# A change to a kernel

A Trainium2 kernel in raw Bass. Each change is traced through the code before it is run; then its result is given, and at the end why.

## The inputs

From the reference program:

~~~python
kernel_name = 'mk_gnn_resnorm_d1_gnn_r32_ecaa13'
_drawn_inputs = setup_inputs
def setup_inputs(seed: int=0):
    np.random.seed(seed)
    _w = jnp.asarray
    def _rec_inputs():
        import jax
        import jax.numpy as jnp
        _gk = jax.random.key(seed)
        x = -7.329e-05 + 0.9999 * jax.random.normal(jax.random.fold_in(_gk, 1), (50000, 512), jnp.float32)
        _s = jax.random.randint(jax.random.fold_in(_gk, 2), (12500,), 0, 50000, jnp.int32)
        _d = jax.random.randint(jax.random.fold_in(_gk, 3), (12500,), 0, 50000, jnp.int32)
        _loop = jnp.arange(50000, dtype=jnp.int32)
        src = jnp.concatenate([_s, _d, _loop])
        dst = jnp.concatenate([_d, _s, _loop])
        _o = jnp.argsort(dst, stable=True)
        src = src[_o]
        dst = dst[_o]
        return (x, src, dst)
    x, src, dst = _rec_inputs()
    def _L0_gnn_setup():
        import jax, jax.numpy as jnp
        import numpy as np
        N = 3125
        E = 25000
        D_IN = 512
        D_OUT = 512
        EPS = 1e-05
        key = jax.random.key(seed)
        k = jax.random.split(key, 7)
        x = jax.random.normal(k[0], (N, D_IN), dtype=jnp.float32)
        edge_index = jax.random.randint(k[1], (2, E), 0, N, dtype=jnp.int64)
        W_l = jax.random.normal(k[2], (D_OUT, D_IN), dtype=jnp.float32) * 0.02
        b_l = jnp.zeros((D_OUT,), dtype=jnp.float32)
        W_r = jax.random.normal(k[3], (D_OUT, D_IN), dtype=jnp.float32) * 0.02
        gamma = jnp.ones((D_OUT,), dtype=jnp.float32)
        beta = jnp.zeros((D_OUT,), dtype=jnp.float32)
        return {'x': x, 'edge_index': edge_index, 'W_l': W_l, 'b_l': b_l, 'W_r': W_r, 'gamma': gamma, 'beta': beta}
    _L0_gnn_all = _L0_gnn_setup()
    _L0_gnn_in = {k: v for k, v in _L0_gnn_all.items() if k in ('W_l', 'b_l', 'W_r', 'gamma', 'beta')}
    del _L0_gnn_all
    return {'x': x, 'src': src, 'dst': dst, 'L0_gnn_W_l': _L0_gnn_in['W_l'], 'L0_gnn_b_l': _L0_gnn_in['b_l'], 'L0_gnn_W_r': _L0_gnn_in['W_r'], 'L0_gnn_gamma': _L0_gnn_in['gamma'], 'L0_gnn_beta': _L0_gnn_in['beta']}
def setup_inputs(seed=0):
    import zlib
    import numpy as np
    out = dict(_drawn_inputs(seed))
    spreads = {'L0_gnn_b_l': (0.0, 0.1), 'L0_gnn_gamma': (1.0, 0.2), 'L0_gnn_beta': (0.0, 0.1)}
    factors = {}
    for name, (base, spread) in spreads.items():
        noise = np.random.default_rng([zlib.crc32(name.encode()), seed]).standard_normal(out[name].shape)
        drawn = base * np.exp(spread * noise) if base else spread * noise
        out[name] = jnp.asarray(drawn.astype(out[name].dtype))
    for name, factor in factors.items():
        out[name] = (out[name] * factor).astype(out[name].dtype)
    return out
~~~

## The kernel

This version passes the check below. Parts that the changes do not touch are left out, as marked.

~~~python
from contextlib import ExitStack
import concourse.bass as bass
from concourse import mybir
ALU = mybir.AluOpType
ACT = mybir.ActivationFunctionType
AX = mybir.AxisListType
F32 = mybir.dt.float32
F32R = mybir.dt.float32r
BF16 = mybir.dt.bfloat16
I32 = mybir.dt.int32
U32 = mybir.dt.uint32
P = 128
TG = 5
GR = TG * P
PW = 2 * P
WIN = 10
# ... lines 17 to 22 left out
BEHIND = 1
# ... lines 24 to 28 left out
NB2 = 9
# ... lines 30 to 33 left out
):
    N, D = x.shape
    E = src.shape[0]
    KC = D // P
    G = N // GR
    LAST = N - G * GR
    U = G
    TILES = -(-N // P)
    LAST_ROWS = N - (TILES - 1) * P
    EB = largest_divisor(E, P)
    NB = E // EB
    BP = largest_divisor(NB, P)
    BC = NB // BP
    HALF = WIN // 2 * U
    assert D == KC * P and KC * P == 512 and 0 < LAST <= P and N + 2 * P < EMPTY and HALF <= 512
    assert G % 2 == 0 and (G - FRONT) % 2 == 0 and WIN * EB >= PW and G > FRONT + 8 and FRONT == MIDDLE + 4 and NB2 < G - 2
# ... lines 50 to 52 left out
    h_dram = nc.dram_tensor("h_scratch", (N + 2 * P, D), F32).ap()
    def rows_in(g):
        return LAST if isinstance(g, int) and g == G else P
    def tiles_in(g):
        return 1 if isinstance(g, int) and g == G else TG
    def group_of(t, g):
        if isinstance(g, int) and g == G:
            return t[G * GR:N, :]
        return t[bass.ds(g * GR, GR), :].rearrange("(p t) f -> p t f", t=TG)
    def part_of(tile, g):
        return tile[0:LAST, 0, :] if isinstance(g, int) and g == G else tile
    def stored(g):
        return 8 * (g - g % 2) + 16
    with ExitStack() as ctx:
        def sem(name):
            return ctx.enter_context(nc.semaphore(name))
# ... lines 69 to 74 left out
        ones_ff = sb("ones_ff", [P, P], F32)
# ... lines 76 to 80 left out
        eps_c = sb("eps_c", [P, 1], F32)
        dump = sb("dump", [P, 2], F32)
# ... lines 83 to 92 left out
        h_out = s1("h_out", [P, 2, TG, D], F32)
# ... lines 94 to 118 left out
        before = s0("before", [BP, BC, U], BF16)
# ... lines 120 to 145 left out
        acc1 = sr("acc1", [P, TG, D], F32)
        acc2 = sr("acc2", [P, TG, D], F32)
        hs = sr("hs", [P, 2, TG, D], F32)
# ... lines 149 to 165 left out
        e_count = sg("e_count", [P, 1], F32)
        general.close()
        xn = sr("xn", [P, 2, D], F32)
        xf = sr("xf", [P, 2, 2, D], F32)
        xe = sr("xe", [P, D], F32)
        xe_hi = sr("xe_hi", [P, D], F32R)
        xe_lo = sr("xe_lo", [P, D], F32R)
        dd = sr("dd", [P, 2, D], F32)
        zz = sr("zz", [P, 2, 2, D], F32)
        spread = sr("spread", [P, PW], F32R)
        hot = sr("hot", [P, HOTS, P], BF16)
        hotx = sr("hotx", [P, WIN, P], BF16)
# ... lines 178 to 188 stand in the diff
        nm2 = s2("nm2", [P, 4, 8], F32)
        sd2 = s2("sd2", [P, 4, 8], F32)
        rs2 = s2("rs2", [P, 4, 8], F32)
        nr2 = s2("nr2", [P, 4, 8], F32)
        pd = [ps("pd0"), ps("pd1")]
        pe_, px, pz, psl, p6, p7 = (ps(n) for n in ("pe", "px", "pz", "psl", "p6", "p7"))
        banks = [(pe_, px), (pz, psl), (p6, p7)]
        spread_to, turned = (pe_, p6), (px, p7)
        z_to = (pz, px)
        turn = [pe_, px, pz, psl, *pd]
        inverse = [p7[:, 8 * r:8 * r + 8] for r in range(4)]
        s_wl_in, s_wr_in, s_src, s_dst, s_vec = (sem(n) for n in (
            "wl_loaded", "wr_loaded", "src_loaded", "dst_loaded", "vec_loaded"))
        s_pad, s_const, s_pool0 = sem("padding_set"), sem("constants_ready"), sem("pool_step")
        s_wc, s_wch, s_wcl, s_wlh, s_wll = (sem(n) for n in ("wc_summed", "wc_hi", "wc_lo", "wl_hi", "wl_lo"))
        s_pv, s_gv = sem("vector_step"), sem("general_vector_step")
        s_tot, s_base, s_before, s_first, s_pick = (sem(n) for n in (
            "blocks_counted", "blocks_summed", "blocks_before", "first_blocks", "picks_ready"))
        s_cast, s_parts, s_win, s_got = (sem(n) for n in ("parts_cast", "parts_ready", "windows_picked", "windows_copied"))
        s_slot0, s_rank, s_member, s_xrank = (sem(n) for n in (
            "slots_marked", "slots_ranked", "extras_marked", "extras_ranked"))
        s_cov, s_covs, s_flag, s_clear = (sem(n) for n in (
            "edges_covered", "cover_summed", "left_over_ready", "sums_cleared"))
        s_xt = [sem(f"xT_loaded{b}") for b in range(2)]
        s_xh, s_xlp, s_xld = sem("x_hi_ready"), sem("x_lo_by_pool"), sem("x_lo_by_vector")
        s_dm, s_ev = sem("h_summed"), sem("h_copied")
        s_st = [sem(f"h_stored{b}") for b in range(2)]
        s_hot, s_slot, s_ct, s_idx, s_wgt = (sem(n) for n in (
            "one_hots_built", "slots_filled", "slots_copied", "indices_ready", "weights_ready"))
        s_is = sem("index_steps")
        s_gn = [sem(f"rows_gathered{h}") for h in range(2)]
        s_gf = [sem(f"neighbours_gathered{h}") for h in range(2)]
        s_ge = sem("extras_gathered")
        s_go = sem("gather_allowed")
        s_t, s_xeh, s_xel, s_spread = (sem(n) for n in (
            "differences_begun", "extras_hi", "extras_lo", "spread_ready"))
        s_e, s_d, s_x, s_dh, s_dl, s_z, s_ze = (sem(n) for n in (
            "extras_spread", "differences_ready", "differences_transposed", "dT_hi_ready", "dT_lo_ready",
            "z_summed", "z_copied"))
        s_sc = [[sem(f"z_added{h}_{b}") for b in range(2)] for h in range(2)]
        s_sl = [sem(f"h_loaded{b}") for b in range(2)]
        s_sl_end = [sem(f"h_end_loaded{i}") for i in range(3)]
        s_a1, s_sq, s_a2 = sem("sums_taken"), sem("squares_ready"), sem("squares_taken")
        s_fz, s_fzd = sem("dump_cleared"), sem("dump_set")
        s_zero, s_zf, s_blk, s_sle, s_eq, s_er, s_sg, s_ss, s_sp, s_sa, s_scg = (sem(n) for n in (
            "zeros_ready", "general_sums_cleared", "block_free", "edges_loaded", "same_row_steps", "repeats_found",
            "sources_gathered", "sums_gathered", "block_summed", "sums_added", "sums_scattered"))
        s_ml, s_mc, s_mm, s_ms, s_mnext = (sem(n) for n in (
# ... lines 237 to 243 stand in the diff
        s_h2e = sem("h2_end_loaded")
        s_x2 = [sem(f"x2_loaded{i}") for i in range(NB2)]
        s_os = [sem(f"out_stored{i}") for i in range(NB2)]
        s_mul, s_add, s_y, s_nm, s_q2, s_sd, s_rs, s_oa, s_od, s_on = (sem(n) for n in (
            "scaled", "shifted", "y_ready", "mean_ready", "squares2_ready", "deviation_ready", "offset_ready",
            "normalised_by_act", "inverse_ready", "normalised_by_dve"))
        block = ctx.enter_context(nc.Block())
        def lo_by_dve(g):
            return KC * g - KC * MIDDLE + KC + 1
        def turns():
            return range(-EARLY, G + LAG + 1)
        later = [(g, t) for g in range(FRONT, G + 1) for t in range(tiles_in(g))]
# ... lines 256 to 259 left out
                return len(later)
            return TG * EARLY + (len(later) - HELD - TG * EARLY) * (u + 1) // (U - REACH)
        def tiles_at(u):
            return later[tiles_by(u - 1):tiles_by(u)]
        def lows(u, places):
            return lambda place: [g + 1 for i, (later_by, at) in enumerate(places) if at == place
                                  for n, (g, t) in enumerate(tiles_at(u - later_by)) if n == i and t == 2 and g < G]
        def pair_at(u):
            return u if 0 <= u < U else None
        def sums_of(g):
            return h_out[:, g % 2] if isinstance(g, int) and G - 2 <= g < G else hs[:, g % 2]
        def read_back(g):
# ... lines 272 to 277 stand in the diff
            return ((0, 2), (2, TG)) if k == G - 1 else ((0, tiles_in(k)),)
        def scales(k):
            return [(t, t + 1) for t in range(tiles_in(k))] if k < 2 or k >= G - 3 else [(0, tiles_in(k))]
        def scaled(k, t):
            return sum(len(scales(j)) for j in range(k)) + 1 + [a <= t < b for a, b in scales(k)].index(True)
        def means(k, t):
            return sum(tiles_in(j) if fine(j) else 1 for j in range(k)) + 1 + (t if fine(k) else 0)
        def by_vector(k):
            return k in (G - 2, G)
# ... lines 287 to 293 stand in the diff
        def _(sp):
            def load_xT(g):
                b = g % 2 if isinstance(g, int) else None
                sp.dma_start(raw[:, b, :, 0:LAST] if g == G else raw[:, b],
                             xT_part if g == G else xT_whole[g]).then_inc(s_xt[b], 16)
            load_xT(0)
            for s, w, m in ((s_wl_in, wT_l, 0), (s_wr_in, wT_r, 1)):
                sp.dma_start(w_raw[:, m], w.rearrange("(c p) f -> p c f", p=P)).then_inc(s, 16)
            sp.dma_start(src_i[:, :, 0:EB], src.rearrange("(c b p) -> b c p", b=BP, p=EB)).then_inc(s_src, 16)
            wide, lot = EB + 2, BP * EB
            def blocks(first, pattern):
                return bass.AP(dst.tensor, first * EB - 1, [*pattern, [1, wide]])
# ... lines 306 to 316 left out
            for h in range(2):
                sp.dma_start(h_dram[N + h * P:N + h * P + P, :], scale_b[:]).then_inc(s_fzd, 16)
            def after_group(g, b):
                if not isinstance(g, int) or g + 2 <= G:
                    sp.wait_ge(s_dm, TG * g + TG)
                    if isinstance(g, int) and g + 2 == G:
# ... lines 323 to 325 left out
                sp.wait_ge(s_ev, TG * g + tiles_in(g))
                sp.dma_start(group_of(h_dram, g), part_of(h_out[:, b], g)).then_inc(s_st[b], 16)
            for g in range(FRONT):
                after_group(g, g % 2)
            def load_sums(g):
                b = g % 2
                sp.wait_ge(s_st[b], stored(g))
                last = min(g + BEHIND, U - 1)
                for h in range(2):
                    for v in (last - 1, last):
                        sp.wait_ge(s_sc[h][v % 2], 16 * (v // 2) + 16)
                if G - 2 <= g < G:
                    sp.wait_ge(s_st[0], stored(G))
                    sp.wait_ge(s_st[1], stored(G - 1))
                elif g >= 2:
                    sp.wait_ge(s_a2, g - 1 if g < G else G - 3)
# ... lines 342 to 354 stand in the diff
                    load2_x(k)
            sp.wait_ge(s_flag, 1)
            with sp.If(sp.value_load(left_over[0:1, 0:1], min_val=0, max_val=1) > 0):
                with sp.Fori(0, (G - FRONT) // 2 - 1) as q:
                    for b in range(2):
                        after_group(2 * q + (FRONT + b), b)
                for g in range(G - 2, G + 1):
                    after_group(g, g % 2)
                sp.wait_ge(s_zero, 1)
                with sp.Fori(0, TILES - 1) as d:
                    sp.dma_start(sum_dram[bass.ds(d * P, P), :], e_sum[:]).then_inc(s_zf, 16)
                sp.dma_start(sum_dram[N - LAST_ROWS:N, :], e_sum[0:LAST_ROWS, :]).then_inc(s_zf, 16)
                sp.wait_ge(s_zf, 16 * TILES)
                sp.sem_inc(s_blk, 1)
# ... lines 369 to 377 left out
                def mean_tile(d, n):
# ... lines 379 to 383 left out
                    sp.sem_inc(s_mnext, 1)
# ... lines 385 to 389 left out
                sp.wait_ge(s_ev, TG * G + 1)
                def correct(g):
                    sp.dma_start(part_of(hs[:, 0], g), group_of(mean_dram, g)).then_inc(s_c[0], 16)
                    sp.dma_start(part_of(hs[:, 1], g), group_of(x, g)).then_inc(s_c[0], 16)
                    sp.dma_start(part_of(h_out[:, 0], g), group_of(h_dram, g)).then_inc(s_c[0], 16)
                    sp.wait_ge(s_c[6], TG * g + tiles_in(g))
                    sp.dma_start(group_of(h_dram, g), part_of(h_out[:, 0], g)).then_inc(s_c[7], 16)
                    sp.wait_ge(s_c[7], 16 * g + 16)
                    sp.sem_inc(s_mnext, 1)
                    sp.wait_ge(s_c[9], g + 1)
                    sp.sem_inc(s_mnext, 1)
                with sp.Fori(0, G) as g:
# ... lines 402 to 407 stand in the diff
                    for g, t in tiles_at(u):
                        if t == tiles_in(g) - 1:
# ... lines 410 to 416 stand in the diff
                        sp.wait_ge(s_ge, 16 * U)
# ... lines 418 to 424 stand in the diff
            load2(KEPT, NB2 - 1)
            sp.wait_ge(s_bnr, 1)
            load2(NB2 - 1, NB2)
            def store2(k):
                i = k % NB2
                for a, b in pieces(k):
                    if by_vector(k):
                        sp.wait_ge(s_on, 1 + (k == G) * TG + b - 1)
                    else:
                        sp.wait_ge(s_oa, by_act(k) - tiles_in(k) + b)
                    sp.dma_start(piece_of(out, k, a, b), piece(hb[i], k, a, b)).then_inc(s_os[i], 16)
            for k in range(G + 1):
                store2(k)
                if k + NB2 <= G:
# ... lines 439 to 445 stand in the diff
        @block.tensor
        def _(pe):
            def product(g, b, t):
                n, i = rows_in(g), (b + t) % 2
                cols = slice(t * P, t * P + n)
                if t == 0:
                    if isinstance(g, int) and g < MIDDLE:
                        pe.wait_ge(s_xlp, KC * g + KC if g > 0 else 1)
                    else:
                        pe.wait_ge(s_xld, lo_by_dve(g))
                if not isinstance(g, int) or TG * g + t >= 2:
                    pe.wait_ge(s_ev, TG * g + t - 1)
                for kc in range(KC):
                    if isinstance(g, int) and g == 0 and t == 0:
# ... lines 460 to 463 left out
                    pe.matmul(pd[i][0:n, :], hi, wc["hi"][:, kc, :], start=kc == 0, stop=False)
                    pe.matmul(pd[i][0:n, :], hi, wc["lo"][:, kc, :], start=False, stop=False)
                    last = pe.matmul(pd[i][0:n, :], lo, wc["hi"][:, kc, :], start=False, stop=kc == KC - 1)
                last.then_inc(s_dm, 1)
            def sum_blocks():
# ... lines 469 to 471 left out
                for s in range(1, BC):
                    last = pe.matmul(psl[0:BP, s:BC], ones_b[0:BP, 0:BP], tot_b[:, 0:BC - s], start=False, stop=s == BC - 1)
                last.then_inc(s_base, 1)
            def find_first():
                pe.wait_ge(s_before, 1)
                for c in range(BC):
                    last = pe.matmul(p6[:, 0:U], ones_b[0:BP, :], before[:, c, :], start=c == 0, stop=c == BC - 1)
                last.then_inc(s_first, 1)
            def pick_windows(a):
# ... lines 481 to 487 left out
                for j in range(2):
                    for c in range(BC):
                        last = pe.matmul(banks[a % 3][j][0:EB, 0:HALF], part_b[:, a, c, :],
                                         pick[:, c, j * WIN // 2:(j + 1) * WIN // 2, :].rearrange("p w u -> p (w u)"),
                                         start=c == 0, stop=c == BC - 1)
                    last.then_inc(s_win, 1)
            def half(t, j):
                return t[0:EB, j * WIN // 2:(j + 1) * WIN // 2, :].rearrange("p w u -> p (w u)")
            def rank_slots():
                pe.wait_ge(s_slot0, 1)
                pe.wait_ge(s_got, 14)
                for j in range(2):
                    last = pe.matmul(banks[0][j][0:EB, 0:HALF], tri[0:EB, 0:EB], half(b2["slot"], j), start=True, stop=True)
                last.then_inc(s_rank, 1)
            def rank_extras():
                pe.wait_ge(s_member, 1)
                for j in range(2):
                    pe.matmul(banks[1][j][0:EB, 0:HALF], tri[0:EB, 0:EB], half(b2["member"], j), start=True, stop=False)
                    last = pe.matmul(banks[1][j][0:EB, 0:HALF], ones_b[0:EB, 0:EB], half(b2["sofar"], j),
                                     start=False, stop=True)
                last.then_inc(s_xrank, 1)
            def sum_cover():
                pe.wait_ge(s_cov, 1)
                pe.matmul(p6[0:1, 0:1], cov[0:EB, 0:1], ones_ff[0:EB, 0:1], start=True, stop=False)
                pe.matmul(p6[0:1, 0:1], qs[0:BP, :], ones_ff[0:BP, 0:1], start=False, stop=True).then_inc(s_covs, 1)
# ... lines 513 to 520 left out
            for g in range(FRONT):
                for t in range(TG):
                    product(g, g % 2, t)
                    for step in between.get((g, t), ()):
                        step()
            def fill_slots(u):
# ... lines 527 to 532 left out
                for w in range(WIN):
                    last = pe.matmul(psl[:, 16:20], hotx[0:EB, w, :], valsx[0:EB, w, u, :], start=w == 0, stop=w == WIN - 1)
                last.then_inc(s_slot, 1)
# ... lines 536 to 544 left out
            def transpose_difference(u, h):
# ... lines 546 to 550 left out
                for kc in range(KC):
                    last = pe.transpose(turned[h][:, kc * P:(kc + 1) * P], dd[:, h, kc * P:(kc + 1) * P], ident[:])
                last.then_inc(s_x, 1)
            def times_wl(out_bank, n, h=0):
                for kc in range(KC):
# ... lines 556 to 558 left out
                    last = pe.matmul(out_bank[0:n, :], lo, wl["hi"][:, kc, :], start=False, stop=kc == KC - 1)
                return last
# ... lines 561 to 567 left out
            def sum_columns(m, acc, tiles):
                for t in tiles:
                    last = pe.matmul(pd[m][:], ones_ff[:], acc[:, t, :], start=t == 1, stop=t == 0)
                return last
            pe.wait_ge(s_flag, 1)
            with pe.If(pe.value_load(left_over[0:1, 0:1], min_val=0, max_val=1) > 0):
# ... lines 574 to 584 left out
                def correct(g, t):
# ... lines 586 to 588 left out
                    if t > 0 or not isinstance(g, int):
                        pe.wait_ge(s_c[4], TG * g + t)
                    for kc in range(KC):
                        last = pe.transpose(px[:, kc * P:kc * P + n], hs[0:n, 0, t, kc * P:(kc + 1) * P], ident[0:n, 0:n])
                    last.then_inc(s_c[2], 1)
                    pe.wait_ge(s_c[4], TG * g + t + 1)
                    if t > 0 or not isinstance(g, int):
                        pe.wait_ge(s_c[6], TG * g + t)
                    times_wl(pz, n).then_inc(s_c[5], 1)
                pe.wait_ge(s_wll, KC)
                with pe.Fori(0, G) as g:
                    for t in range(TG):
                        correct(g, t)
                correct(G, 0)
# ... lines 603 to 610 stand in the diff
                    def plain(i):
                        for g, t in tiles[i:i + 1]:
                            product(g, g % 2, t)
                    if a is not None:
                        spread_extras(a, 0)
                    plain(0)
                    if a is not None:
                        spread_extras(a, 1)
                    plain(1)
                    if a is not None:
                        transpose_difference(a, 0)
                    plain(2)
                    if a is not None:
                        transpose_difference(a, 1)
                    plain(3)
                    if a is not None:
                        correction(a, 0)
                    plain(4)
                    if u + 2 < U:
                        fill_slots(u + 2)
                    if a is not None:
# ... lines 632 to 648 stand in the diff
                n = LAST if isinstance(g, int) and g == G else GR
                if kc == 0:
                    act.wait_ge(s_xt[b], 8 * (g - b) + 16)
                    if not isinstance(g, int) or g >= 2:
                        act.wait_ge(s_dm, TG * g - TG)
                act.activation(x_hi[:, b, kc, 0:n], raw[:, b, kc, 0:n], ACT.Copy).then_inc(s_xh, 1)
            def copy_h(g, b, t):
                n = rows_in(g)
                act.wait_ge(s_dm, TG * g + t + 1)
                if t == 0 and (not isinstance(g, int) or g >= 2):
                    act.wait_ge(s_st[b], 8 * (g - b))
                act.activation(h_out[0:n, b, t, :], pd[(b + t) % 2][0:n, :], ACT.Copy).then_inc(s_ev, 1)
# ... lines 661 to 675 left out
            for g in range(FRONT):
                for t in range(TG):
# ... lines 678 to 683 left out
                    for a in between.get((g, t), ()):
# ... lines 685 to 691 left out
                act.wait_ge(s_x, 2 * u + h + 1)
                if u > 0:
                    act.wait_ge(s_z, 2 * u + h - 1)
                act.activation(dT_hi[h][:].rearrange("p c r -> p (c r)"), turned[h][:], ACT.Copy).then_inc(s_dh, 1)
            def copy_z(u, h):
                act.wait_ge(s_z, 2 * u + h + 1)
                act.wait_ge(s_wgt, u + 1)
                if u > 1:
                    act.wait_ge(s_sc[h][u % 2], 16 * (u // 2))
                act.activation(zz[:, u % 2, h, :], z_to[h][:], ACT.Copy, scale=wgt[:, u % 4, h:h + 1]).then_inc(s_ze, 1)
            def square(g, t):
# ... lines 703 to 709 stand in the diff
                    for b in range(2):
                        for t in range(TG):
                            copy_h(2 * q + (FRONT + b), b, t)
                            if t < KC:
                                x_high(2 * q + (FRONT + b + 1), 1 - b, t)
                for g in range(G - 2, G + 1):
                    for t in range(tiles_in(g)):
                        copy_h(g, g % 2, t)
                        if t < KC and g < G:
                            x_high(g + 1, (g + 1) % 2, t)
                def correct(g):
                    for t in range(tiles_in(g)):
                        n = rows_in(g)
                        act.wait_ge(s_c[2], TG * g + t + 1)
                        if t > 0 or not isinstance(g, int):
# ... lines 725 to 727 left out
                    act.wait_ge(s_c[6], TG * g + tiles_in(g))
                    act.activation(part_of(hs[:, 1], g), part_of(h_out[:, 0], g), ACT.Square).then_inc(s_c[8], 1)
# ... lines 730 to 732 left out
            with act.Else():
                for u in turns():
# ... lines 735 to 744 left out
                    if sp_ is not None:
                        for t in range(3, tiles_in(sp_)):
                            square(sp_, t)
                    plain(tiles[0:2])
                    if a is not None:
                        difference_high(a, 0)
                    plain(tiles[2:3])
                    if a is not None:
                        difference_high(a, 1)
                    plain(tiles[3:4])
                    if pair_at(u + 1) is not None:
                        extras_high(u + 1)
                    if a is not None:
                        copy_z(a, 0)
                    plain(tiles[4:])
# ... lines 760 to 766 stand in the diff
            def means2(k, a, b):
                n, r = rows_in(k), k % 4
                act.wait_ge(s_y, TG * k + b)
                act.activation(nm2[0:n, r, a:b], sum2[0:n, r, a:b], ACT.Copy, scale=-1.0 / D).then_inc(s_nm, 1)
            def squares2(k):
                i, n = k % NB2, rows_in(k)
                if not fine(k):
                    means2(k, 0, tiles_in(k))
                for t in range(tiles_in(k)):
                    if fine(k):
                        means2(k, t, t + 1)
                    act.wait_ge(s_nm, means(k, t))
                    act.activation(hb[i][0:n, t, :], xb[i][0:n, t, :], ACT.Square, bias=nm2[0:n, k % 4, t:t + 1],
                                   accum_out=ssq2[0:n, k % 4, t:t + 1]).then_inc(s_q2, 1)
                act.wait_ge(s_q2, TG * k + tiles_in(k))
                act.activation(sd2[0:n, k % 4, 0:tiles_in(k)], ssq2[0:n, k % 4, 0:tiles_in(k)], ACT.Sqrt,
                               bias=eps_c[0:n], scale=1.0 / D).then_inc(s_sd, 1)
            def normalise(k):
                i, n = k % NB2, rows_in(k)
                act.wait_ge(s_rs, k + 1)
                for t in range(tiles_in(k)):
                    act.activation(hb[i][0:n, t, :], xb[i][0:n, t, :], ACT.Identity, bias=nr2[0:n, k % 4, t:t + 1],
# ... lines 789 to 794 left out
        def _(dve):
# ... lines 796 to 800 left out
            def x_low(g, b, kc):
                n = LAST if isinstance(g, int) and g == G else GR
# ... lines 803 to 810 left out
            dve.sem_inc(s_xld, 1)
            dve.memset(eps_c[:], EPS)
# ... lines 813 to 821 left out
            for kc in range(KC):
                dve.tensor_tensor(w_raw[:, 1, kc, :], w_raw[:, 0, kc, :], w_raw[:, 1, kc, :], ALU.add).then_inc(s_wc, 1)
# ... lines 824 to 840 left out
            dve.scalar_tensor_tensor(e1["code"][:], e1["loop"][:], 2.0, e1["start"][:], ALU.mult, ALU.add)
            link(dve.scalar_tensor_tensor(e1["bad"][:], e1["unsorted"][:], -float(E), e1["start"][:], ALU.mult, ALU.add))
            link(dve.tensor_reduce(tot[:], e1["slot"][:], AX.X, ALU.add))
            dve.tensor_copy(tot_b[:], tot[:]).then_inc(s_tot, 1)
            link(dve.tensor_tensor(e1["bad"][:], e1["bad"][:], e1["pure"][:], ALU.add))
            dve.tensor_reduce(qs[0:BP], e1["bad"][:], AX.XY, ALU.add)
            dve.tensor_scalar(part_b[:, 0], e1["code"][:], 1.0, None, ALU.add)
# ... lines 848 to 853 left out
            link(dve.tensor_tensor(last_f[:], psl[0:BP, 0:BC], tot[:], ALU.add))
            for c in range(BC):
                last = dve.tensor_scalar(before[:, c, :], d256[0:BP, :], last_f[:, c:c + 1], None, ALU.is_ge)
            last.then_inc(s_before, 1)
# ... lines 858 to 864 left out
            for c in range(BC):
                last = dve.tensor_tensor(pick[:, c], first_s[0:BP].unsqueeze(1).to_broadcast([BP, WIN, U]),
                                         block_id[0:BP, c].unsqueeze(2).to_broadcast([BP, WIN, U]), ALU.is_equal)
            last.then_inc(s_pick, 1)
# ... lines 869 to 880 left out
            link(dve.scalar_tensor_tensor(vb, bhi, 256.0, blo, ALU.mult, ALU.add))
            dve.scalar_tensor_tensor(active, code, 0.5, va, ALU.is_ge, ALU.mult)
            link(dve.tensor_tensor(vb, vb, vd, ALU.add))
            link(dve.tensor_tensor(vb, vb, each(d256_1), ALU.subtract))
            dve.wait_ge(s_got, 14)
            link(dve.scalar_tensor_tensor(va, dhi, 256.0, dlo, ALU.mult, ALU.add))
# ... lines 887 to 889 left out
            link(dve.tensor_tensor(va, active, loop, ALU.add))
# ... lines 891 to 901 left out
            for j in range(2):
                lot = slice(j * WIN // 2, (j + 1) * WIN // 2)
                last = dve.tensor_tensor(srel[:, lot].rearrange("p w u -> p (w u)"), banks[0][j][a, 0:HALF],
                                         vb[:, lot].rearrange("p w u -> p (w u)"), ALU.add)
            link(last)
# ... lines 907 to 911 left out
            link(dve.tensor_scalar(valsx[a, :, :, 1], srel, 1.0, None, ALU.add))
# ... lines 913 to 916 left out
            link(dve.tensor_tensor(va, va, vb, ALU.add))
            link(dve.scalar_tensor_tensor(b2["member"][a], code, 1.0, va, ALU.is_equal, ALU.mult))
            for w in range(1, WIN):
                link(dve.tensor_tensor(b2["sofar"][a, w], b2["sofar"][a, w - 1], b2["member"][a, w - 1], ALU.add))
            dve.sem_inc(s_member, 1)
            dve.tensor_reduce(cov[a, 0:1], seen[a], AX.XY, ALU.add)
            x_lows_of(MIDDLE + 2)
            dve.wait_ge(s_xrank, 1)
            for j in range(2):
                lot = slice(j * WIN // 2, (j + 1) * WIN // 2)
                last = dve.scalar_tensor_tensor(vb[:, lot].rearrange("p w u -> p (w u)"), banks[1][j][a, 0:HALF], 1.0,
                                                b2["member"][a, lot].rearrange("p w u -> p (w u)"), ALU.add, ALU.mult)
            link(last)
# ... lines 930 to 934 left out
            link(dve.tensor_scalar(left_f[0:1, :], p6[0:1, 0:1], -1.0, float(E + N), ALU.mult, ALU.add))
# ... lines 936 to 945 left out
            def indices(u):
# ... lines 947 to 954 left out
                dve.scalar_tensor_tensor(idxf[:], view[:, :, 0:2], 256.0, view[:, :, 2:4], ALU.mult, ALU.add)
                dve.tensor_scalar(ndeg[:, k, :], view[:, 0:2, 4], -1.0, None, ALU.mult)
                link(dve.tensor_tensor(cnt[:], view[:, 0:2, 4], view[:, 0:2, 5], ALU.add), s_is)
                dve.tensor_scalar(gi[:, k, :], idxf[:].rearrange("p a b -> p (a b)"), float(EMPTY), None, ALU.add)
                dve.scalar_tensor_tensor(si[:, k, :], idxf[:, 0:2, 0], float(EMPTY), dump[:], ALU.add, ALU.min).then_inc(s_idx, 1)
# ... lines 960 to 962 left out
            def begin(u, h):
# ... lines 964 to 967 left out
                dve.scalar_tensor_tensor(xf[:, b, h, :], xn[:, h, :], ndeg[:, u % 4, h:h + 1], xf[:, b, h, :],
                                         ALU.mult, ALU.add).then_inc(s_t, 1)
# ... lines 970 to 975 left out
            def difference(u, h):
# ... lines 977 to 980 left out
                dve.tensor_tensor(dd[:, h, :], spread_to[h][:], xf[:, u % 2, h, :], ALU.add).then_inc(s_d, 1)
# ... lines 982 to 987 left out
            def take_sums(g):
                n, t = rows_in(g), tiles_in(g)
                dve.wait_ge(read_back(g), stored(g) if g < G - 2 else 16)
                dve.wait_ge(s_clear, 1)
                if g > 0:
                    dve.wait_ge(s_a1, g)
                dve.tensor_tensor(acc1[0:n, 0:t], acc1[0:n, 0:t], sums_of(g)[0:n, 0:t], ALU.add).then_inc(s_a1, 1)
            def take_squares(g):
                n, t = rows_in(g), tiles_in(g)
                dve.wait_ge(s_sq, TG * g + t)
                if g > 0:
                    dve.wait_ge(s_a2, g)
                dve.tensor_tensor(acc2[0:n, 0:t], acc2[0:n, 0:t], sums_of(g)[0:n, 0:t], ALU.add).then_inc(s_a2, 1)
            dve.wait_ge(s_flag, 1)
            with dve.If(dve.value_load(left_over[0:1, 0:1], min_val=0, max_val=1) > 0):
# ... lines 1003 to 1013 left out
                with dve.Fori(0, NB) as n:
# ... lines 1015 to 1025 left out
                    dve.scalar_tensor_tensor(e_write[a], repeated[a], float(EMPTY), e_dst_f[a], ALU.mult, ALU.add)
                    dve.wait_ge(s_sp, n + 1)
                    dve.wait_ge(s_ss, 16 * n + 16)
                    dve.tensor_tensor(e_sum[a, 0:D], pe_[a, :], e_sum[a, 0:D], ALU.add)
                    dve.tensor_tensor(e_sum[a, D:CW], psl[a, 0:CW - D], e_sum[a, D:CW], ALU.add).then_inc(s_sa, 1)
# ... lines 1031 to 1040 left out
                def correct(g):
                    m, tiles = rows_in(g), tiles_in(g)
                    dve.wait_ge(s_c[0], 48 * g + 48)
                    dve.tensor_tensor(hs[0:m, 0, 0:tiles], hs[0:m, 0, 0:tiles], hs[0:m, 1, 0:tiles],
                                      ALU.subtract).then_inc(s_c[1], 1)
                    for t in range(tiles):
# ... lines 1047 to 1050 left out
                        dve.tensor_tensor(h_out[0:m, 0, t, :], pz[0:m, :], h_out[0:m, 0, t, :], ALU.add).then_inc(s_c[6], 1)
                    dve.wait_ge(s_c[6], TG * g + tiles)
                    dve.tensor_tensor(acc1[0:m, 0:tiles], acc1[0:m, 0:tiles], h_out[0:m, 0, 0:tiles], ALU.add)
                    dve.wait_ge(s_c[8], g + 1)
                    dve.tensor_tensor(acc2[0:m, 0:tiles], acc2[0:m, 0:tiles], hs[0:m, 1, 0:tiles], ALU.add).then_inc(s_c[9], 1)
# ... lines 1056 to 1059 left out
                dve.sem_inc(s_done, 1)
            with dve.Else():
                for u in turns():
# ... lines 1063 to 1085 left out
                    x_lows(3)
                    if u == U + 1:
                        take_squares(sums_at(u - 1))
                    if sums_at(u) is not None:
                        take_sums(sums_at(u))
                    if u == U:
                        take_squares(sums_at(u - 1))
                    if pair_at(u + 1) is not None:
                        extras_low(u + 1)
                        begin(u + 1, 0)
                        begin(u + 1, 1)
                    x_lows(4)
# ... lines 1098 to 1103 stand in the diff
            dve.wait_ge(s_bs, 1)
            dve.wait_ge(s_vec, 48)
            dve.wait_ge(s_b2, 1)
            dve.scalar_tensor_tensor(bn[2], pd[1][:], 1.0 / N, bn[1], ALU.mult, ALU.subtract).then_inc(s_b1, 1)
            dve.wait_ge(s_b1, 1)
            dve.tensor_scalar(bn[2], bn[2], 0.0, None, ALU.max).then_inc(s_b1, 1)
            dve.scalar_tensor_tensor(bn[0], pd[0][:], 1.0 / N, vec_b[:, 0], ALU.mult, ALU.add)
            dve.wait_ge(s_b2, 2)
# ... lines 1112 to 1117 stand in the diff
            def shift(k, t):
                i, n, m = k % NB2, rows_in(k), TG * k + t
                dve.wait_ge(s_mul, scaled(k, t))
                if m >= len(turn):
                    dve.wait_ge(s_y, m - len(turn) + 1)
                dve.tensor_tensor(turn[m % len(turn)][0:n, :], hb[i][0:n, t, :], p6[0:n, :], ALU.add).then_inc(s_add, 1)
            def sum_y(k, t):
                i, n, m = k % NB2, rows_in(k), TG * k + t
                dve.wait_ge(s_add, m + 1)
                dve.scalar_tensor_tensor(xb[i][0:n, t, :], turn[m % len(turn)][0:n, :], 0.0, xb[i][0:n, t, :],
                                         ALU.max, ALU.add, accum_out=sum2[0:n, k % 4, t:t + 1]).then_inc(s_y, 1)
            def invert(k):
                n, r, t = rows_in(k), k % 4, tiles_in(k)
# ... lines 1131 to 1135 left out
            def normalise(k):
                i, n = k % NB2, rows_in(k)
                dve.wait_ge(s_rs, k + 1)
                for t in range(tiles_in(k)):
                    dve.tensor_scalar(hb[i][0:n, t, :], xb[i][0:n, t, :], nm2[0:n, k % 4, t:t + 1], rs2[0:n, k % 4, t:t + 1],
                                      ALU.add, ALU.mult).then_inc(s_on, 1)
            for k in range(G + 1):
                tiles = tiles_in(k)
                dve.wait_ge(s_x2[k % NB2], 16 * (k // NB2) + 16)
# ... lines 1145 to 1161 left out
        def _(pool):
# ... lines 1163 to 1166 left out
            pool.memset(ones_ff[:], 1.0)
# ... lines 1168 to 1180 left out
            number(dump[:], [[P, 2]], N, 1).then_inc(s_const, 1)
            def x_low(g, b, kc):
                n = LAST if isinstance(g, int) and g == G else GR
# ... lines 1184 to 1199 left out
            pool.memset(acc1[:], 0.0)
            pool.memset(acc2[:], 0.0).then_inc(s_clear, 1)
# ... lines 1202 to 1206 left out
            with pool.If(left > 0):
# ... lines 1208 to 1211 left out
                with pool.Fori(0, NB) as n:
                    pool.wait_ge(s_sle, 48 * n + 48)
                    pool.sem_inc(s_go, 1)
# ... lines 1215 to 1217 left out
                    pool.sem_inc(s_go, 1)
                    indexed(e_sum[0:EB, :], sum_dram[:, :], N, e_write[0:EB, :], scatter=True).then_inc(s_scg, 16)
                    pool.wait_ge(s_scg, 16 * n + 16)
                    pool.sem_inc(s_blk, 1)
            with pool.Else():
# ... lines 1223 to 1239 left out
                def add_z(u, h):
# ... lines 1241 to 1248 left out
                            pool.wait_ge(s_st[g % 2], stored(g))
                    by = bass.IndirectOffsetOnAxis(ap=si[:, u % 4, h:h + 1], axis=0)
                    pool.indirect_dma_start(out=h_dram[:, :], out_offset=by, in_=zz[:, u % 2, h, :], in_offset=None,
                                            bounds_check=N + 2 * P - 1, oob_is_err=True,
                                            compute_op=ALU.add).then_inc(s_sc[h][u % 2], 16)
                for u in turns():
                    p = pair_at(u)
                    if pair_at(u + 1) is not None:
                        gather(u + 1, 0)
                        gather(u + 1, 1)
                    if pair_at(u - 1) is not None:
# ... lines 1260 to 1270 stand in the diff
                                       scale_b[0:n].unsqueeze(1).to_broadcast([n, b - a, D]), ALU.mult).then_inc(s_mul, 1)
def kernel(**inputs):
    import numpy as np
    import concourse.bacc as bacc
    from concourse.bass_utils import run_bass_kernel_spmd
    x = inputs["x"]
    n, d = x.shape
    whole = n // GR * GR
    arrays = {
        "x": x,
        "xT_whole": x[:whole].reshape(n // GR, P, TG, d // P, P).transpose(0, 4, 3, 2, 1),
# ... lines 1282 to 1298 left out
~~~

## The check

Each version is built for the chip and then run in the instruction-level simulator with its race detector on. The run must end, and the outputs must be finite and agree with the reference within bounds. A version can fail by a data race, a semaphore race, a deadlock, NaN or inf, wrong values, a read of memory that it has not written, or a refusal by the build. The simulator fills memory that was never written with NaN and refuses most reads of bytes that still belong to an earlier tile. The race detector takes semaphore waits and drains, with what follows from them, as order. Queue order serves between TensorE's matmuls and transposes, except in the row-tile case below; on another engine it does not order a compute instruction's write after an earlier compute instruction's read, whatever the distance. It also counts as data races, when nothing orders them, two engines on one PSUM bank and 32-partition quadrant, reads included; two matmuls from different row tiles of one tiling mode into one bank and quadrant; and two Pool instructions in which different Q7 cores both read or both write the same 16 partitions, the cores being counted from each operand's start partition. A wait on an engine's compute instruction covers its earlier compute instructions. Most reads of SBUF or PSUM bytes last written under another tensor's name are refused, padding included.

## Change 1, to the kernel above

~~~diff
--- before.py
+++ after.py
@@ -178,11 +178,10 @@
         right.close()
         one.close()
         s2 = allocator(ctx)
-        EARLY2, KEPT = 2, 6
+        THERE, EARLY2, KEPT = 2, 3, 7
         hx = s2("hx", [P, NB2, 2, TG, D], F32)
-        places = (0, 1, 3, 4, 5, 6, 2, 7, 8)
-        hb = [hx[:, i, 0] for i in places]
-        xb = [hx[:, i, 1] for i in places]
+        hb = [hx[:, 2, (G - 2) % 2], hx[:, 2, (G - 1) % 2], hx[:, 1, 0], *(hx[:, i, 0] for i in range(3, NB2))]
+        xb = [hx[:, 0, 0], hx[:, 0, 1], hx[:, 1, 1], *(hx[:, i, 1] for i in range(3, NB2))]
         bn = [hb[NB2 - 1][:, i, :] for i in range(5)]
         sum2 = s2("sum2", [P, 4, 8], F32)
         ssq2 = s2("ssq2", [P, 4, 8], F32)
@@ -237,7 +236,8 @@
             "sums_loaded", "mean_steps", "means_ready", "means_stored", "means_written"))
         s_c = [sem(f"general_{n}") for n in ("loaded", "difference", "transposed", "hi", "lo", "product", "added",
                                              "stored", "squared", "taken")]
-        s_sqs = sem("last_squares_summed")
+        s_q0, s_sqs = sem("first_squares_summed"), sem("last_squares_summed")
+        s_fold, s_b0, s_scale = sem("sums_folded"), sem("first_columns_summed"), sem("scale_ready")
         s_done, s_bs, s_b1, s_b2, s_bnr = (sem(n) for n in (
             "phase_one_done", "columns_summed", "bn_vector", "bn_scalar", "bn_ready"))
         s_h2 = [sem(f"h2_loaded{i}") for i in range(NB2)]
@@ -272,6 +272,13 @@
             return s_sl_end[g - G + 2] if isinstance(g, int) and g >= G - 2 else s_sl[g % 2]
         def sums_at(u):
             return u - LAG if 0 <= u - LAG <= G else None
+        def squares_of(g):
+            return {G - 2: hs[:, (G - 1) % 2], G - 1: acc2}.get(g, sums_of(g)) if isinstance(g, int) else sums_of(g)
+        def group_at(k):
+            return k + (G - THERE if k < THERE else -THERE if k < G else 0)
+        def loads_of(k):
+            i = k % NB2
+            return 16 * (k // NB2) + (0 if i < THERE else 16)
         def fine(k):
             return k < 1 or k >= G - 1
         def pieces(k):
@@ -287,7 +294,7 @@
         def by_act(k):
             return sum(tiles_in(j) for j in range(k + 1) if not by_vector(j))
         def piece_of(t, k, a, b):
-            return group_of(t, k)[:, a:b, :] if k < G else group_of(t, k)
+            return group_of(t, group_at(k))[:, a:b, :] if k < G else group_of(t, k)
         def piece(tile, k, a, b):
             return tile[:, a:b, :] if k < G else part_of(tile, k)
         @block.sync
@@ -342,13 +349,15 @@
                 sp.dma_start(part_of(sums_of(g), g), group_of(h_dram, g)).then_inc(read_back(g), 16)
             def load2_h(k):
                 i = k % NB2
+                if k < THERE:
+                    return
                 if k >= NB2:
                     sp.wait_ge(s_os[i], 16 * (k // NB2))
                 for a, b in pieces(k):
                     sp.dma_start(piece(hb[i], k, a, b), piece_of(h_dram, k, a, b)).then_inc(s_h2[i] if a == 0 else s_h2e, 16)
             def load2_x(k):
                 i = k % NB2
-                sp.dma_start(part_of(xb[i], k), group_of(x, k)).then_inc(s_x2[i], 16)
+                sp.dma_start(part_of(xb[i], k), group_of(x, group_at(k))).then_inc(s_x2[i], 16)
             def load2(first, end):
                 for k in range(first, end):
                     load2_h(k)
@@ -402,6 +411,8 @@
                     correct(g)
                 correct(G)
                 sp.wait_ge(s_done, 1)
+                for k in range(THERE):
+                    sp.dma_start(hb[k], group_of(h_dram, group_at(k))).then_inc(read_back(group_at(k)), 16)
                 load2(0, KEPT)
             with sp.Else():
                 for u in turns():
@@ -410,7 +421,7 @@
                             after_group(g, g % 2)
                     if u == U - REACH:
                         sp.wait_ge(s_dm, TG * G + 1)
-                        load2(0, 1)
+                        load2(0, THERE)
                     if sums_at(u + 1) is not None:
                         load_sums(sums_at(u + 1))
                     if u == U - 1:
@@ -418,7 +429,7 @@
                         for h in range(2):
                             sp.wait_ge(s_gn[h], 16 * U)
                             sp.wait_ge(s_gf[h], 16 * U)
-                        load2(1, EARLY2)
+                        load2(THERE, EARLY2)
                 sp.wait_ge(s_z, 2 * U)
                 load2(EARLY2, KEPT)
             sp.wait_ge(s_done, 1)
@@ -439,7 +450,7 @@
                     load2_x(k + NB2)
                 if k >= 1 and k - 1 + NB2 < G:
                     load2_h(k - 1 + NB2)
-                if k == G - NB2 + 4:
+                if k == G - NB2 + 6:
                     load2_h(G)
             for i in range(NB2):
                 sp.wait_ge(s_os[i], 16 * sum(len(pieces(k)) for k in range(i, G + 1, NB2)))
@@ -603,8 +614,7 @@
                 pe.wait_ge(s_done, 1)
                 for m, acc in enumerate((acc1, acc2)):
                     sum_columns(m, acc, range(1, TG))
-                    last = sum_columns(m, acc, (0,))
-                last.then_inc(s_bs, 1)
+                    sum_columns(m, acc, (0,)).then_inc((s_b0, s_bs)[m], 1)
             with pe.Else():
                 for u in turns():
                     a, tiles = pair_at(u), tiles_at(u)
@@ -632,17 +642,24 @@
                         correction(a, 1)
                 pe.wait_ge(s_a2, G - 2)
                 for t in range(TG):
-                    pe.matmul(pd[1][:], ones_ff[:], acc2[:, t, :], start=t == 0, stop=False)
-                for g in range(G - 2, G + 1):
+                    last = pe.matmul(pd[1][:], ones_ff[:], acc2[:, t, :], start=t == 0, stop=False)
+                last.then_inc(s_q0, 1)
+                def last_squares(g, t):
                     n = rows_in(g)
-                    for t in range(tiles_in(g)):
-                        pe.wait_ge(s_sq, TG * g + t + 1)
-                        last = pe.matmul(pd[1][:], ones_ff[0:n, :], sums_of(g)[0:n, t, :], start=False, stop=g == G)
+                    return pe.matmul(pd[1][:], ones_ff[0:n, :], squares_of(g)[0:n, t, :], start=False, stop=g == G)
+                for t in range(TG):
+                    pe.wait_ge(s_sq, TG * (G - 2) + t + 1)
+                    last_squares(G - 2, t)
+                pe.wait_ge(s_fold, 3)
+                pe.matmul(pd[0][:], ones_ff[:], acc1[:, 0, :], start=True, stop=True).then_inc(s_b0, 1)
+                pe.wait_ge(s_sq, TG * (G - 1) + TG)
+                last_squares(G - 1, TG - 1)
+                pe.wait_ge(s_fold, 5)
+                last_squares(G - 1, 0)
+                pe.wait_ge(s_sq, TG * G + 1)
+                last = last_squares(G, 0)
                 last.then_inc(s_sqs, 1)
-                pe.wait_ge(s_a1, G)
-                sum_columns(0, acc1, range(1, TG))
-                pe.wait_ge(s_a1, G + 1)
-                sum_columns(0, acc1, (0,)).then_inc(s_bs, 1)
+                pe.sem_inc(s_bs, 1)
         @block.scalar
         def _(act):
             def x_high(g, b, kc):
@@ -703,7 +720,9 @@
                 n = rows_in(g)
                 if t == 0:
                     act.wait_ge(s_a1, g + 1)
-                act.activation(sums_of(g)[0:n, t, :], sums_of(g)[0:n, t, :], ACT.Square).then_inc(s_sq, 1)
+                    if g == G - 2:
+                        act.wait_ge(s_q0, 1)
+                act.activation(squares_of(g)[0:n, t, :], sums_of(g)[0:n, t, :], ACT.Square).then_inc(s_sq, 1)
             act.wait_ge(s_flag, 1)
             with act.If(act.value_load(left_over[0:1, 0:1], min_val=0, max_val=1) > 0):
                 with act.Fori(0, (G - FRONT) // 2 - 1) as q:
@@ -760,7 +779,8 @@
                     if s is not None:
                         for t in range(min(3, tiles_in(s))):
                             square(s, t)
-            act.wait_ge(s_bs, 1)
+            act.activation(dump[:, 0:1], eps_c[:], ACT.Sqrt)
+            act.wait_ge(s_b0, 1)
             act.activation(bn[1], pd[0][:], ACT.Square, scale=1.0 / N).then_inc(s_b2, 1)
             act.wait_ge(s_b1, 2)
             act.activation(bn[3], bn[2], ACT.Sqrt, bias=eps_c[:]).then_inc(s_b2, 1)
@@ -1098,6 +1118,16 @@
                     if 0 <= u + 2 < U:
                         indices(u + 2)
                 dve.wait_ge(s_a1, G + 1)
+                dve.tensor_tensor(acc1[:, 0:2], acc1[:, 0:2], acc1[:, 2:4], ALU.add).then_inc(s_fold, 1)
+                dve.wait_ge(s_fold, 1)
+                dve.tensor_tensor(acc1[:, 0], acc1[:, 0], acc1[:, 1], ALU.add).then_inc(s_fold, 1)
+                dve.wait_ge(s_fold, 2)
+                dve.tensor_tensor(acc1[:, 0], acc1[:, 0], acc1[:, 4], ALU.add).then_inc(s_fold, 1)
+                squares = squares_of(G - 1)
+                dve.wait_ge(s_sq, TG * (G - 1) + 4)
+                dve.tensor_tensor(squares[:, 0:2], squares[:, 0:2], squares[:, 2:4], ALU.add).then_inc(s_fold, 1)
+                dve.wait_ge(s_fold, 4)
+                dve.tensor_tensor(squares[:, 0], squares[:, 0], squares[:, 1], ALU.add).then_inc(s_fold, 1)
                 dve.wait_ge(s_a2, G - 2)
                 dve.wait_ge(s_sqs, 1)
                 dve.sem_inc(s_done, 1)
@@ -1112,6 +1142,7 @@
             link(dve.reciprocal(bn[4], bn[3]))
             dve.tensor_tensor(bn[1], vec_b[:, 0], bn[0], ALU.subtract)
             link(dve.tensor_tensor(scale_b[:], bn[4], vec_b[:, 1], ALU.mult))
+            dve.sem_inc(s_scale, 1)
             link(dve.tensor_tensor(bn[1], bn[1], scale_b[:], ALU.mult))
             link(dve.tensor_tensor(p6[:], bn[1], vec_b[:, 2], ALU.add))
             dve.sem_inc(s_bnr, 1)
@@ -1260,11 +1291,14 @@
                         add_z(u - 1, 1)
                     if p is not None:
                         add_z(p, 0)
-            pool.wait_ge(s_bnr, 1)
+            pool.wait_ge(s_scale, 1)
             for k in range(G + 1):
                 i, n = k % NB2, rows_in(k)
                 for j, (a, b) in enumerate(scales(k)):
-                    pool.wait_ge(s_h2[i], 16 * (k // NB2) + 16)
+                    if k < THERE:
+                        pool.wait_ge(read_back(group_at(k)), 16)
+                    else:
+                        pool.wait_ge(s_h2[i], loads_of(k))
                     if any(0 < p[0] < b for p in pieces(k)):
                         pool.wait_ge(s_h2e, 16)
                     pool.tensor_tensor(hb[i][0:n, a:b], hb[i][0:n, a:b],
~~~

### Trace

1. The hunks, in order.
- Layout: `THERE, EARLY2, KEPT = 2, 3, 7`. `hb[0]`, `hb[1]` become the halves of `hx[:, 2]`; `xb[0]`, `xb[1]` the halves of `hx[:, 0]`; `hb[2]`, `xb[2]` are `hx[:, 1]`.
- Semaphores `s_q0`, `s_fold`, `s_b0`, `s_scale` are new.
- Helpers `squares_of`, `group_at`, `loads_of`; `piece_of` permutes groups.
- SP: `load2_h(k)` returns for k < 2; `load2_x` permutes; the general branch loads `hb[0]`, `hb[1]` explicitly; the load schedule shifts; the `load2_h(G)` trigger moves.
- PE: `s_b0` after the sums; last squares reordered, partly over folded data; banks `pd[0]`, `pd[1]`.
- ACT: squares go to `squares_of`, with a wait on `s_q0`; a Sqrt into `dump`; then the wait on `s_b0`.
- DVE: five folds, then `s_scale`.
- Pool: starts at `s_scale`, and for k < 2 waits on `read_back`.

2. Numbers. N = 50000, GR = 640, G = U = 78, LAST = 80, D = 512. One [TG, D] F32 block is 10240 bytes per partition. `hx` is 9·2·10240 = 184320 bytes, as before. `hx[:, 2]` is 20480 bytes, exactly the size of `h_out` [2, 5, 512]. `group_at(0)` = 76, `group_at(1)` = 77, `group_at(2)` = 0, `group_at(77)` = 75, and `group_at(78)` = 78: a permutation, so every output group is stored once.

3. Do the shifted loads touch bytes sooner than before? At `u == U - REACH` the old `load2(0, 1)` filled both halves of `hx[:, 0]`. The new `load2(0, 2)` puts only x into those halves. At `u == U - 1`, k = 2 fills `hx[:, 1]`, which the old k = 1 did. Then `load2(3, 7)` fills `hx[:, 3..6]`, as the old k = 2..5 did through `places`. `hx[:, 7]` waits for `s_done` and `hx[:, 8]`, which holds `bn`, for `s_bnr`. The footprints match in time.

4. Load counts. k = 9 in slot 0: `loads_of(9)` = 16·1 + 0 = 16; k = 0 issued no h load, so k = 9's load is the first 16. k = 11 in slot 2 waits 32, after k = 2 and k = 11. For k = 78, slot 6, `loads_of` is 16·8 + 16 = 144, nine loads (6, 15, ..., 78). Its load now comes after `store2(75)` and waits `s_os[6]` ≥ 128, which stores 6..69 give. These close.

5. Does `square(76)` waiting on `s_q0` close a cycle? PE raises it after its turns and `s_a2` ≥ 76, the squares of groups 0..75. The printed DVE code takes `sums_at(u - 1)` squares at `u == U + 1` before `take_sums`. LAG itself is in an omitted line; LAG = 3 fits the counts, with group 76 squared at turn 79. No pair runs there, so PE needs nothing further from ACT for its turns. No cycle appears in the printed lines.

6. Are the square targets free? `squares_of(76)` is `hs[:, 1]`, which held group 75; `s_q0` follows `s_a2` ≥ 76, so that data is consumed. `squares_of(77)` is `acc2`, read by five matmuls before `s_q0`. A TensorE completion covers its earlier instructions. `squares_of(78)` stays `hs[:, 0]`. All ordered.

7. Folds. `s_fold` 1..3 reduce `acc1` to tile 0, each one waiting for the previous; the first follows `s_a1` ≥ 79. The square folds wait `s_sq` ≥ 77·5 + 4 = 389, tiles 0..3 of group 77, then 4. PE reads tile 4 after `s_sq` ≥ 390 and tile 0 after `s_fold` ≥ 5. Tiles 0..4 are each counted once. `pd[0]` takes its one `start=True` matmul after `s_fold` 3, and behind that lie the final h copies, through the `s_st` and `s_ev` waits. `pd[1]` is another bank, so the open group there keeps its written bits; the Trainium skill's PSUM page puts the clear on the whole bank of the output alone.

8. Early Sqrt and early scaling. The Sqrt writes a column of `dump`; its last printed reader, `indices`, lies well before, and the value is not used later. `s_scale` follows `link` on `scale_b`, and `link` waits elsewhere in this chain before dependants; its body is omitted. ACT's read of `pd[0]` follows `s_b0`. Pool's first multiply is SBUF only, so it is legal on GpSimd.

9. Who writes `hb[0]` and `hb[1]` before Pool reads them? On the usual branch the new guard is `if k < THERE: return`, so no DMA writes `hx[:, 2]`. Pool waits `pool.wait_ge(read_back(group_at(k)), 16)`: `s_sl_end[0]` and `s_sl_end[1]`, raised by `sp.dma_start(part_of(sums_of(g), g), ...)`. `sums_of(76)` returns `h_out[:, 0]` and `sums_of(77)` `h_out[:, 1]`. The change counts on `h_out` lying at the bytes of `hx[:, 2]`, and on those groups no longer being squared in place.

10. Does that reuse stand? `h_out` is made by `s1("h_out", ...)` and `hx` by `s2("hx", ...)`: two tensors with two names. If the addresses coincide, the values and order are right, but Pool's `pool.tensor_tensor(hb[i][0:n, a:b], hb[i][0:n, a:b], ...)` for k = 0 reads under `hx` what was last written under `h_out`. The check refuses exactly that. If the addresses do not coincide, nothing filled those bytes with h at all. No printed instruction rewrites them under `hx` in the usual branch before that read.

11. Is the usual branch the one taken? The general branch does write `hb[k]` under `hx`: `sp.dma_start(hb[k], group_of(h_dram, group_at(k)))`. It runs only when `left_over` is positive. There are 25000 non-loop edges over 50000 rows, giving about 50000·(1 − e^−0.5) ≈ 19673 rows with neighbours, against 78·256 = 19968 slots, a margin of several deviations. A window set holds 10·125 = 1250 edges, where 256 such rows need about 650 including loops. The extras' limit sits partly in omitted lines, but the data looks like what the fast branch was sized for.

12. Weighing. Semaphore counts, folds, bank use and load timing all close. The remaining fault is the first Pool multiply of phase two, at k = 0, reading `hx[:, 2, 0]` that only `h_out` has filled. It is met on every schedule of the fast branch, ahead of any output. The forecast is a refused read of bytes that still belong to another tensor.

Verdict before the run: it reads memory that it has not written, or goes out of bounds (chance of passing: 7 in 100).

### Result

The version read memory that it had not written, or went out of bounds.

~~~text
RuntimeError: Attempt to read data for sbuf tensor hx (id: 113) accessed memory that's potentially conflicting with
  - h_out (line 70, 
~~~

## Trying a fix

Step 10 found it: the message, cut after "line 70", names `hx` as read and `h_out` as conflicting, matching `hb[0]` on `hx[:, 2, 0]` against `sums_of(76)`. The read-back can write under `hx`; redirecting `sums_of` mends `hb[1]` too and keeps the saved loads.

~~~diff
--- before.py
+++ after.py
@@ -268,5 +268,5 @@
             return u if 0 <= u < U else None
         def sums_of(g):
-            return h_out[:, g % 2] if isinstance(g, int) and G - 2 <= g < G else hs[:, g % 2]
+            return hb[g - G + 2] if isinstance(g, int) and G - 2 <= g < G else hs[:, g % 2]
         def read_back(g):
             return s_sl_end[g - G + 2] if isinstance(g, int) and g >= G - 2 else s_sl[g % 2]
~~~

Groups 76 and 77 are now read back, summed, squared and multiplied under `hx`, and each DMA fills its whole half. The `s_st` waits still put the last `h_out` stores before those writes, and no count or space changes. The remaining risk is a race that the refusal hid: ACT writes `bn[1]` in `hx[:, 8]` after `s_b0`, before the last square sums end, and the layout of `hs` and `acc2` there rests on left-out lines. Chance of passing: 77 in 100.

The patched version passed the check.

The run confirms that naming the read-back target under `hx` lifts the refusal, and that the feared race on `bn[1]` is not reported; it was not run on a chip. If the addresses coincide, which rests on left-out allocator lines, every transfer and wait stays as it was and only the check is quieted. Nothing of the change is given up. Building `hb[0]` and `hb[1]` from `h_out` would also put writer and reader under one name.

## Why change 1 failed

The deciding rule is in the check's description: most reads of SBUF or PSUM bytes last written under another tensor's name are refused. Before the change `load2_h(k)` wrote every `hb[k]` under `hx` before Pool's multiply, so old bytes of `h_out` were never read through it.

A chip has no tensor names; with coinciding addresses, which are very likely, it would have read the right sums after the same semaphore (the failing version on a chip: not run).

The trace in hindsight. The forecast was right. Step 10 decided it, building on step 9.

Step 11 has a false number: "256 such rows need about 650 including loops". About 39.35% of rows have neighbours, so 256 of them span about 650 rows. The sorted edge list over that span holds 650 loops and about 325 other edges, near 976. That is still below 1250, so the conclusion stands.

The result settles step 11's branch: the general branch writes `hb[k]` under `hx` first. Step 10 left open whether the addresses coincide. The message shows an overlap, and equal sizes, with the neighbouring slots of `hx` in use, make exact coincidence very likely.

Step 8 did not ask whether ACT's earlier write of `bn[1]` meets the last squares; the patched version shows no race there. Step 5's LAG = 3, step 8's `link` and step 11's extras limit rested on left-out lines.

To carry over. When a change drops a load because an earlier phase's buffer already holds the data at the same address, check that the new reader names the tensor that wrote it. In this checker, right bytes and a right semaphore wait are not enough.
